# A change to a kernel

A Trainium2 kernel in raw Bass. Each change is traced through the code before it is run; then its result is given, and at the end why.

## The inputs

The reference program's inputs, by name, type and shape:

~~~text
x: float32 [32, 128, 128]
ctx_1024: float32 [32, 128, 128]
L0_xattn_Wq: float32 [128, 128]
L0_xattn_Wk: float32 [128, 128]
L0_xattn_Wv: float32 [128, 128]
L0_xattn_Wo: float32 [128, 128]
L0_xattn_bq: float32 [128]
L0_xattn_bk: float32 [128]
L0_xattn_bv: float32 [128]
L0_xattn_bo: float32 [128]
L0_ffn_gate_w: float32 [8, 128]
L0_ffn_w1: float32 [8, 512, 128]
L0_ffn_w2: float32 [8, 128, 512]
L1_xattn_Wq: float32 [128, 128]
L1_xattn_bq: float32 [128]
L1_xattn_Wk: float32 [128, 128]
L1_xattn_bk: float32 [128]
L1_xattn_Wv: float32 [128, 128]
L1_xattn_bv: float32 [128]
L1_xattn_Wo: float32 [128, 128]
L1_xattn_bo: float32 [128]
L1_ffn_Wr: float32 [8, 128]
L1_ffn_W1: float32 [8, 512, 128]
L1_ffn_b1: float32 [8, 512]
L1_ffn_W2: float32 [8, 128, 512]
L1_ffn_b2: float32 [8, 128]
L2_xattn_Wq1: float32 [16, 128, 8]
L2_xattn_Wk1: float32 [16, 128, 8]
L2_xattn_Wv1: float32 [16, 128, 8]
L2_xattn_bv1: float32 [16, 8]
L2_xattn_Wq2: float32 [16, 128, 8]
L2_xattn_Wk2: float32 [16, 128, 8]
L2_xattn_Wv2: float32 [16, 128, 8]
L2_xattn_bv2: float32 [16, 8]
L2_xattn_g1: float32 [128]
L2_xattn_be1: float32 [128]
L2_xattn_g2: float32 [128]
L2_xattn_be2: float32 [128]
L2_xattn_g3: float32 [128]
L2_xattn_be3: float32 [128]
L2_xattn_Wf1: float32 [128, 512]
L2_xattn_bf1: float32 [512]
L2_xattn_Wf2: float32 [512, 128]
L2_xattn_bf2: float32 [128]
L2_ffn_rW1: float32 [64, 128]
L2_ffn_rb1: float32 [64]
L2_ffn_ln_g: float32 [64]
L2_ffn_ln_b: float32 [64]
L2_ffn_rW2: float32 [8, 64]
L2_ffn_rb2: float32 [8]
L2_ffn_qW: float32 [8, 128, 128]
L2_ffn_qb: float32 [8, 128]
L2_ffn_kW: float32 [8, 128, 128]
L2_ffn_kb: float32 [8, 128]
L2_ffn_vW: float32 [8, 128, 128]
L2_ffn_vb: float32 [8, 128]
L2_ffn_oW: float32 [8, 128, 128]
L2_ffn_ob: float32 [8, 128]
L3_xattn_q_w: float32 [128, 128]
L3_xattn_q_b: float32 [128]
L3_xattn_k_w: float32 [128, 128]
L3_xattn_k_b: float32 [128]
L3_xattn_v_w: float32 [128, 128]
L3_xattn_v_b: float32 [128]
L3_xattn_o_w: float32 [128, 128]
L3_xattn_o_b: float32 [128]
L3_ffn_router_kernel_DE: float32 [128, 8]
L3_ffn_kernel_gating_EDF: float32 [8, 128, 256]
L3_ffn_kernel_up_EDF: float32 [8, 128, 256]
L3_ffn_kernel_down_EFD: float32 [8, 256, 128]
~~~

## The kernel

This version passes the check below. Parts that the changes do not touch are left out, as marked.

~~~python
from contextlib import ExitStack
import numpy as np
import concourse.bass as bass
from concourse import mybir
F32 = mybir.dt.float32
BF16 = mybir.dt.bfloat16
I32 = mybir.dt.int32
ALU = mybir.AluOpType
ACT = mybir.ActivationFunctionType
AX = mybir.AxisListType
P = 128
NSEQ = 32
NB = 2
STREAMS = 2
HALF = NSEQ // STREAMS
PAIRS = HALF // NB
# ... lines 17 to 19 left out
BANDS = 4
HB = H // BANDS
NE = 8
# ... lines 23 to 29 left out
CH = 4
CH3 = 2
STEPS = 14
HP = H // 2
HE = P // 2
# ... lines 35 to 50 stand in the diff
    "1000000000000000000022a43ab06b29b35ce83e44d6c2fec08a9c93e5b49d552c7fea39941c60f134d150a704bcb00708b7"
    "5148786043252444027ffe7d97301bf6dddb9d6d86e1adb7375b9836756f9ce7b3c4084a24bb5b3a580b9d35a9560d0b699c"
# ... lines 53 to 60 left out
STREAM_SIGNALS = [
# ... lines 62 to 77 left out
    "slots_ready",
    "e_summed",
# ... lines 80 to 85 stand in the diff
    "combined",
    "stored"]
SIGNALS = [f"{n}{s}" for n in STREAM_SIGNALS for s in range(STREAMS)] \
    + [f"{n}{i}" for n in ("filled", "taken") for i in range(8)] \
    + [f"{n}{s}_{i}" for n in ("expert_in", "last_in") for s in range(STREAMS) for i in range(SLOTS)] \
# ... lines 91 to 97 stand in the diff
    + [f"f1{c}" for c in range(CH)] + ["g1", "be1", "g2", "be2"] + [f"{n}{i}" for n in ("L0q", "L1q") for i in range(HB)]
ROWS = ["L0v", "L0o", "L1v", "L1o", "L2v1", "L2v2", "L3v", "L3o", "g1", "be1", "g2", "be2", "g3", "be3",
# ... lines 100 to 105 stand in the diff
    def next(self, name, k=1):
        self.n[name] = self.n.get(name, 0) + k
        return self.n[name]
    def new(self, name, value):
        if value <= self.seen.get(name, 0):
            return False
        self.seen[name] = value
        return True
class Banks:
    def __init__(self):
        self.turn, self.uses, self.fills = {}, [0] * 8, {}
# ... lines 117 to 122 left out
        self.fills[key] = (i, self.uses[i])
# ... lines 124 to 134 left out
def build(nc, A, out, totals):
    with ExitStack() as ctx:
        def sb(name, shape, dt=F32):
            return ctx.enter_context(nc.sbuf_tensor(name, shape, dt))
        def two(name, shape, dt=F32):
            return [sb(f"{name}{s}", shape, dt) for s in range(STREAMS)]
# ... lines 141 to 148 stand in the diff
        router = sb("router", [P, 3, NE])
        rw1 = sb("rw1", [P, P // 2])
        rw2 = sb("rw2", [P // 2, NE])
        cols = sb("cols", [P, len(COLS)])
        rows = sb("rows", [P, len(ROWS), P])
        rrow = sb("rrow", [P, 3, P // 2])
        rb2 = sb("rb2", [P, NE])
        ebias = sb("ebias", [NE, P])
        vbias = sb("vbias", [P, HP, NE])
        rope = sb("rope", [P, 2, P])
        ident = sb("ident", [P, P])
        identb = sb("identb", [P, 2, P], BF16)
        masks = sb("masks", [P, 4, MASK_COLS], BF16)
        countb = sb("countb", [P, 2, P], BF16)
        band = sb("band", [P, HB])
        tri = sb("tri", [P, NE, NE])
        region = sb("region", [P, NE])
# ... lines 166 to 176 stand in the diff
        qfs, kf = two("qfs", [P, 2, NT]), two("kf", [P, NT])
        qf, qs = ([qfs[s][:, i, :] for s in range(STREAMS)] for i in range(2))
        qb = two("qb", [P, NT], BF16)
        qm, km = two("qm", [P, HB, NT]), two("km", [P, HB, NT], BF16)
        vaug = two("vaug", [P, NB, H, D + 1])
        mx = two("mx", [P, NB, H], BF16)
        ex = two("ex", [P, BANDS, HB, P])
        oT = [two(f"oT{b}_", [P, 512]) for b in range(NB)]
# ... lines 185 to 187 left out
        logit, top, lex, wts = (two(n, [P, NB, NE]) for n in ("logit", "top", "lex", "wts"))
        lmax, lsum = two("lmax", [P, NB]), two("lsum", [P, NB])
        cmp1 = [hh_tok[s][:, 0, :].rearrange("p (b e f) -> p b e f", b=NB, e=NE) for s in range(STREAMS)]
        cmp2 = [hh_tok[s][:, 1, :].rearrange("p (b e f) -> p b e f", b=NB, e=NE) for s in range(STREAMS)]
# ... lines 192 to 211 stand in the diff
        last_back = [hid[s][:].rearrange("p a c n -> p (a c n)").rearrange("p (r b i f) -> p r b i f", b=NB, i=2, f=P)
                     for s in range(STREAMS)]
        eq = [[qm[s][:, 0:2, :], qm[s][:, 2:4, :], qfs[s][:]] for s in range(STREAMS)]
        ek = [two(f"ek{i}_", [P, NT]) for i in range(3)]
# ... lines 216 to 229 left out
        ek_bf16 = [[ek[i][s][:].bitcast(BF16)[:, 1::2] for i in range(3)] for s in range(STREAMS)]
        eq_bf16 = [[eq[s][i].rearrange("p i n -> p (i n)").bitcast(BF16)[:, 1::2].rearrange("p (i n) -> p i n", i=2)
# ... lines 232 to 238 stand in the diff
        mask_land = hid[0][:].rearrange("p a c n -> p (a c n)")
        masks_f32 = mask_land[:, 0:4 * MASK_COLS].rearrange("p (m k) -> p m k", m=4)
        earlier_f32 = mask_land[:, 4 * MASK_COLS:4 * MASK_COLS + P]
        x_dram = A["x"].rearrange("(s b) t f -> s t b f", b=HALF)
# ... lines 243 to 256 left out
        def chunk(c):
            return slice(c * P, (c + 1) * P)
# ... lines 259 to 261 left out
        def _(pe):
            w = Counts()
            pe.wait_ge(sem["first_weights_in"], 16 * n_first)
            pe.wait_ge(sem["consts_set"], CONSTS)
# ... lines 266 to 270 left out
            def filled(mm, *key):
                mm.then_inc(sem[f"filled{banks.fills[key][0]}"], 1)
# ... lines 273 to 276 left out
            def stream(s):
# ... lines 278 to 282 left out
                def turn_normed(k, idle, src=h_tok[s]):
# ... lines 284 to 286 left out
                    pe.wait_ge(sem[f"ln_ready{s}"], w.next(f"ln_ready{s}"))
# ... lines 288 to 306 left out
                def tail_turn(t):
                    pe.wait_ge(sem[f"tail_ready{s}"], w.next(f"tail_ready{s}"))
# ... lines 309 to 314 left out
                def ranks(t):
                    pe.wait_ge(sem[f"sent_ready{s}"], w.next(f"sent_ready{s}"))
# ... lines 317 to 323 left out
                def attend(k, mask, rot=False, tail=None):
# ... lines 325 to 336 left out
                    def scores(b, j):
                        if b == j == 0:
                            pe.wait_ge(sem[f"keys_ready{s}"], w.next(f"keys_ready{s}"))
                            pe.wait_ge(sem[f"queries_ready{s}"], w.next(f"queries_ready{s}"))
# ... lines 341 to 349 left out
                    def scores_t(b):
                        if b == 0 and rot:
                            pe.wait_ge(sem[f"split_ready{s}"], w.next(f"split_ready{s}"))
# ... lines 353 to 411 left out
                def attention(k, mask, q, value_out, rot=False, tail=None):
                    taken(*k, "hT")
                    project(k, "q", (q, hT[s]), *([(q + "s", hT[s])] if rot else []))
                    yield "q"
                    yield from attend(k, mask, rot, tail)
                    taken(*k, "oT", NB - 1)
                    turn(k, att_tok[s], "attT")
                    yield "att"
                    taken(*k, "attT")
                    by_token(k, "out", W(value_out), attT[s], P)
                    yield "out"
# ... lines 423 to 431 left out
                def mixture(k):
                    layer = k[2]
                    n_hid = CH3 if layer == 3 else CH
                    def turn_rows(t):
# ... lines 436 to 442 stand in the diff
                        taken(*k, "tT", t)
                        ps = open_bank("s1", *k, "h", t)
                        for c in range(CH):
                            mm = nc.tensor.matmul(ps[:, chunk(c)], expert[s][:, t % SLOTS, chunk(c)],
# ... lines 447 to 466 left out
                def gated_attention(k):
# ... lines 468 to 521 left out
                    def turn_mixed(p):
                        pe.wait_ge(sem[f"e_summed{s}"], w.next(f"e_summed{s}", NB))
# ... lines 524 to 530 left out
                    pe.wait_ge(sem[f"r_ready{s}"], w.next(f"r_ready{s}"))
# ... lines 532 to 538 left out
                    pe.wait_ge(sem[f"slots_ready{s}"], w.next(f"slots_ready{s}"))
# ... lines 540 to 543 left out
                    pe.wait_ge(sem[f"wts_ready{s}"], w.next(f"wts_ready{s}"))
# ... lines 545 to 596 left out
                for i in range(PAIRS):
                    tail = (s, i - 1, "B") if i else None
                    k = (s, i, "L1")
                    pe.wait_ge(sem[f"ctx_in{s}"], w.next(f"ctx_in{s}", 16))
# ... lines 601 to 616 left out
                for i in range(PAIRS):
# ... lines 618 to 630 left out
                    pe.wait_ge(sem[f"ctx_in{s}"], w.next(f"ctx_in{s}", 16))
# ... lines 632 to 679 left out
        def _(sp):
            w = Counts()
            def load_pair(s, i):
                sp.dma_start(x_tok[s][:, NB * i:NB * (i + 1), :], x_dram[s, :, NB * i:NB * (i + 1), :])\
                    .then_inc(sem[f"x_in{s}"], 16)
                sp.dma_start(c_st[s][:], c_dram[s, i]).then_inc(sem[f"c_in{s}"], 16)
            load_pair(0, 0)
            for dst, src in first_loads:
                sp.dma_start(dst[:], A[src]).then_inc(sem["first_weights_in"], 16)
            sp.dma_start(mask_land[:, 0:4 * MASK_COLS + P], A["masks"]).then_inc(sem["first_weights_in"], 16)
            sp.dma_start(wproj[:, 0:FIRST_PROJ, :], A["wproj"][:, 0:FIRST_PROJ, :]).then_inc(sem["first_weights_in"], 16)
# ... lines 691 to 693 left out
            for dst, src in loads:
                sp.dma_start(dst[:], A[src]).then_inc(sem["weights_in"], 16)
            sp.dma_start(wproj[:, FIRST_PROJ:, :], A["wproj"][:, FIRST_PROJ:, :]).then_inc(sem["weights_in"], 16)
# ... lines 697 to 707 stand in the diff
                    sp.wait_ge(sem[f"taken{i}"], n)
            plan_regs = [[[sp.alloc_register(f"plan{s}_{i}_{n}") for n in range(2 * BATCH)] for i in range(2)]
                         for s in range(STREAMS)]
# ... lines 711 to 721 stand in the diff
                    taken(*last_use, "v")
                    sp.dma_start(ctxT[s][:], ctx_kept[s][i]).then_inc(sem[f"ctx_in{s}"], 16)
                def mixture(k):
                    layer = k[2]
                    cols_ = MOE_COLS[layer]
                    sent_off = 16 * 2 * HALF * (sorted(MOE_COLS).index(layer) + 1)
                    def read_plan(t):
                        regs = plan_regs[s][t // BATCH % 2]
                        sp.load(regs, plan[s][0:1, t:t + BATCH, :].rearrange("p t i -> p (t i)"))
                        for n in range(BATCH):
                            at[t + n] = (sp.snap(regs[2 * n], min_val=0, max_val=MOE_ROWS - P),
                                         sp.snap(regs[2 * n + 1], min_val=0, max_val=(NE - 1) * P))
                    def load_expert(t):
                        sp.dma_start(expert[s][:, t % SLOTS, 0:cols_], A[f"moe{layer}"][bass.ds(at[t][1], P), :])\
                            .then_inc(sem[f"expert_in{s}_{t % SLOTS}"], 16)
# ... lines 737 to 745 stand in the diff
                    for t in range(EXPERTS_AHEAD):
                        load_expert(t)
                    sp.wait_ge(sem[f"scattered{s}"], sent_off)
# ... lines 749 to 753 left out
                    for n in range(TILES + 2):
                        yield "tile"
                        yield "tile"
                        if n >= 2:
# ... lines 758 to 770 stand in the diff
                    if i + 1 < PAIRS:
                        load_pair(s, i + 1)
                    if s == 0 and i == 0:
                        for part in range(CLEARINGS):
                            clear(0, part)
                    if s == 0 and i == 1:
                        for n in wf:
                            sp.dma_start(wf[n][:], A[n]).then_inc(sem["ffn_weights_in"], 16)
# ... lines 779 to 781 left out
                    yield from attention()
                sp.wait_ge(sem[f"ctx_kept{s}"], 16 * PAIRS)
# ... lines 784 to 800 stand in the diff
                                    "queries")
                    yield from ["gated unit"] * GATED_STEPS
# ... lines 803 to 805 left out
                    yield from idle("kv", "turn")
# ... lines 807 to 814 stand in the diff
            for s in range(STREAMS):
                sp.wait_ge(sem[f"stored{s}"], 16 * PAIRS)
        @block.gpsimd
        def _(pool):
            for s in range(STREAMS):
# ... lines 820 to 828 stand in the diff
            pool.wait_ge(sem["consts_set"], CONSTS)
            def stream(s):
                def root(which=0):
                    pool.wait_ge(sem[f"var_ready{s}"], w.next(f"var_ready{s}"))
                    nc.gpsimd.tensor_tensor(rstd[s][:, which, :], vare[s][:, which, :], power[:], ALU.pow)\
                        .then_inc(sem[f"rstd_ready{s}"], 1)
                def send(i, j):
                    if w.new(f"cleared{s}", 16 * CLEARINGS):
# ... lines 837 to 855 stand in the diff
                            send(tail, n - 7)
# ... lines 857 to 869 stand in the diff
                        send(PAIRS - 1, j)
# ... lines 871 to 881 stand in the diff
                        yield "router"
# ... lines 883 to 900 left out
                for i in range(PAIRS):
# ... lines 902 to 904 left out
                    yield "kv"
# ... lines 906 to 925 stand in the diff
                        root()
# ... lines 927 to 933 stand in the diff
                    yield from units(rooted=True)
# ... lines 935 to 941 left out
                    yield from gated_attention((s, i, "E"))
# ... lines 943 to 955 stand in the diff
        def _(act):
            w = Counts()
            act.wait_ge(sem["first_weights_in"], 16 * n_first)
            act.wait_ge(sem["consts_set"], CONSTS)
            def take(*key):
                i, n = banks.fills[key]
                if w.new(f"filled{i}", n):
                    act.wait_ge(sem[f"filled{i}"], n)
                return bank[i]
            def give(ins, *key):
                ins.then_inc(sem[f"taken{banks.fills[key][0]}"], 1)
            def stream(s):
# ... lines 968 to 1005 left out
                def gate_exp():
                    act.wait_ge(sem[f"router_in{s}"], w.next(f"router_in{s}"))
# ... lines 1008 to 1034 left out
                def attention(k, q, rot=False, tail=None, last_read=None):
                    queries(k, q, True, rot)
                    yield "q"
                    yield from attend(k, tail, last_read)
                    evacuate(attT[s][:], *k, "attT")
                    yield "att"
                    yield "out"
# ... lines 1042 to 1051 left out
                def mixture(k):
                    layer = k[2]
                    for n in range(TILES + 2):
# ... lines 1055 to 1057 left out
                        if 1 <= n <= TILES:
                            t = n - 1
                            ps = take(*k, "h", t)
                            to = t_hid[s][:, t % 2, :]
                            if layer == 0:
                                give(nc.scalar.activation(to, ps[:], ACT.Relu), *k, "h", t)
                            elif layer == 1:
                                for c in range(CH):
                                    at = 512 + CH * P + c
# ... lines 1067 to 1200 left out
        def _(dve):
            w = Counts()
            for i in (4, 5, 6, 7):
                nc.vector.memset(bank[i][:], 0.0).then_inc(sem["consts_set"], 1)
            dve.wait_ge(sem["first_weights_in"], 16 * n_first)
            nc.vector.tensor_copy(masks[:], masks_f32).then_inc(sem["consts_set"], 1)
            nc.vector.tensor_copy(countb[:, 0, :], earlier_f32).then_inc(sem["consts_set"], 1)
            nc.vector.tensor_copy(identb[:, 0, :], ident[:]).then_inc(sem["consts_set"], 1)
            nc.vector.tensor_scalar(identb[:, 1, :], ident[:], -1.0, None, ALU.mult).then_inc(sem["consts_set"], 1)
            nc.vector.memset(pad[:], 0.0).then_inc(sem["consts_set"], 1)
            dve.wait_ge(sem["consts_set"], CONSTS)
            def settle(ins):
                ins.then_inc(sem["dve_step"], 1)
                dve.wait_ge(sem["dve_step"], w.next("dve_step"))
            def take(*key):
                i, n = banks.fills[key]
                if w.new(f"filled{i}", n):
                    dve.wait_ge(sem[f"filled{i}"], n)
                return bank[i]
            def give(ins, *key):
                ins.then_inc(sem[f"taken{banks.fills[key][0]}"], 1)
# ... lines 1222 to 1228 left out
            def stream(s):
                h, hh = h_tok[s], hh_tok[s]
                gated_before, sent_before, stores = 0, 0, [0] * OUT_SLOTS
                def rows_of(i):
# ... lines 1233 to 1247 left out
                def normed(src, dst, gain=None, shift=None, relu=False, which=0):
                    dve.wait_ge(sem[f"rstd_ready{s}"], w.next(f"rstd_ready{s}"))
# ... lines 1250 to 1260 left out
                def turned(src, **kw):
                    normed(src, h, **kw).then_inc(sem[f"ln_ready{s}"], 1)
                    dve.wait_ge(sem[f"ln_ready{s}"], w.next(f"ln_ready{s}"))
                def turned_plain(src):
                    normed(src, src).then_inc(sem[f"ln_ready{s}"], 1)
                    dve.wait_ge(sem[f"ln_ready{s}"], w.next(f"ln_ready{s}"))
# ... lines 1267 to 1272 left out
                def tail_turned(t):
                    nonlocal sent_before
                    if w.new(f"scattered{s}", sent_before):
                        dve.wait_ge(sem[f"scattered{s}"], sent_before)
                    sent_before += 16 * 2 * NB
                    normed(rows_of(t[1]), tail_tok[s], which=1).then_inc(sem[f"tail_ready{s}"], 1)
# ... lines 1279 to 1287 left out
                def rotate(a):
                    a, t = b2(a[s][:]), b2(qs[s][:])
                    nc.vector.tensor_tensor(a, a, over_seqs(rope[:, 0, :]), ALU.mult)
                    settle(nc.vector.tensor_tensor(t, t, over_seqs(rope[:, 1, :]), ALU.mult))
# ... lines 1292 to 1298 stand in the diff
                                                                 x[:, b, :], ALU.mult, ALU.add)
                        if j == 0:
                            settle(ins)
                    ins.then_inc(sem[f"combined{s}"], 1)
                    dve.wait_ge(sem[f"combined{s}"], w.next(f"combined{s}"))
                def gates_in(k, bias=False, by_slot=False):
# ... lines 1305 to 1332 left out
                    else:
# ... lines 1334 to 1337 left out
                        dve.wait_ge(sem[f"sent_ready{s}"], w.next(f"sent_ready{s}"))
# ... lines 1339 to 1344 left out
                def gates_out():
                    dve.wait_ge(sem[f"router_exp{s}"], w.next(f"router_exp{s}"))
                    settle(nc.vector.tensor_tensor(wts[s][:], lex[s][:], top[s][:], ALU.mult))
                    return share(wts)
                def gates_again():
                    dve.wait_ge(sem[f"router_exp{s}"], w.next(f"router_exp{s}"))
                    settle(share(lex))
                    nc.vector.tensor_tensor(logit[s][:], lex[s][:], lsum[s][:].unsqueeze(2)
                                            .to_broadcast([P, NB, NE]), ALU.subtract).then_inc(sem[f"router_in{s}"], 1)
                def tail_rows(t):
                    i, n = t[1], 2 * NB
                    so_far = region[:] if i == 0 else count[s][:, (i - 1) % 2, n, :]
                    ps = take(*t, "ranks")[:, 0:(n + 1) * NE].rearrange("p (j e) -> p j e", e=NE)
                    settle_given(nc.vector.tensor_tensor(count[s][:, i % 2], ps, so_far.unsqueeze(1)
# ... lines 1359 to 1366 stand in the diff
                    blocks = picked[s][:, 0:2 * NB, :].rearrange("p (b i) e -> p b i e", b=NB)
                    settle(nc.vector.tensor_tensor(part[s][:], wts[s][:].unsqueeze(2).to_broadcast([P, NB, 2, NE]), blocks,
                                                   ALU.mult))
                    settle(nc.vector.tensor_reduce(slot_wts[s][:, t[1]], part[s][:], AX.X, ALU.add))
                def make_plan():
# ... lines 1372 to 1375 left out
                    before = plan_cmp[s][:, 0:NE, :]
# ... lines 1377 to 1384 left out
                    settle(nc.vector.tensor_reduce(tile_f[s][:, 1, :], plan_cmp[s], AX.X, ALU.max))
                    nc.vector.tensor_scalar(plan[s][:, :, 1], tile_f[s][:, 0, :], float(P), float(-P), ALU.mult, ALU.add)
                    settle(nc.vector.scalar_tensor_tensor(tile_f[s][:, 2, :], tile_f[s][:, 0, :], float(REGION),
                                                          tile_no[:, 1, :], ALU.mult, ALU.add))
# ... lines 1389 to 1406 stand in the diff
                    phase, i = pair
                    if phase == "A":
# ... lines 1409 to 1460 left out
                def attention(k, x, bias, rot=False, tail=None, coming=None):
                    w.next(f"queries_ready{s}")
                    if rot:
                        taken(*k, "q")
                        rotate(qf)
                        nc.vector.tensor_copy(qb[s][:], qf[s][:]).then_inc(sem[f"queries_ready{s}"], 1)
                    yield "q"
                    yield from attend(k, tail, coming, rot)
                    yield "unit"
                    settle(nc.vector.tensor_tensor(x[:], x[:], row(bias), ALU.add))
                    yield "att"
                    ps = take(*k, "out")
                    settle_given(nc.vector.tensor_tensor(x[:], x[:], b2(ps[:, 0:NT]), ALU.add), *k, "out")
                    norm(x, 1)
                    yield "out"
                def last_tail(t):
# ... lines 1477 to 1482 left out
                    tail_rows(t)
                    dve.wait_ge(sem[f"pos_ready{s}"], PAIRS * ("ABC".index(t[2]) + 1))
# ... lines 1485 to 1491 stand in the diff
                    layer = k[2]
                    for n in range(TILES + 2):
                        yield "tile"
                        if layer == 3 and 1 <= n <= TILES:
                            t = n - 1
                            ps = take(*k, "h", t)
                            dve.wait_ge(sem[f"silu_ready{s}"], w.next(f"silu_ready{s}"))
# ... lines 1499 to 1501 left out
                        if n >= 2:
# ... lines 1503 to 1505 left out
                            if w.new(i, stores[t % OUT_SLOTS]):
                                dve.wait_ge(sem[i], stores[t % OUT_SLOTS])
                            stores[t % OUT_SLOTS] += 16
                            to = t_out[s][:, t % OUT_SLOTS, :]
                            if layer == 1:
                                at = 512 + CH * P + CH
# ... lines 1512 to 1516 left out
                def gated_attention(k, x):
# ... lines 1518 to 1557 left out
                    dve.wait_ge(sem[f"wts_ready{s}"], w.next(f"wts_ready{s}"))
# ... lines 1559 to 1629 left out
                    settle_given(nc.vector.tensor_tensor(ebias[:], ebias[:], ps[0:NE, 0:P], ALU.add), "ebias")
                    nc.vector.memset(pad[:], 0.0).then_inc(sem["bias_in"], 1)
                yield "gather"
                for i in range(PAIRS):
# ... lines 1634 to 1645 left out
                    dve.wait_ge(sem[f"queries_ready{s}"], w.next(f"queries_ready{s}"))
# ... lines 1647 to 1705 left out
def laid_out(i):
# ... lines 1707 to 1771 left out
    a["masks"] = np.concatenate([np.where(m, 0.0, NEG) for m in allowed] + [earlier], 1).astype(np.float32)
    own = np.arange(P)[:, None] // D % NE == np.arange(NE)[None, :]
    a["vbias"] = np.where(own[:, None, :], pairs(f["L2_ffn_vb"]).T[:, :, None], 0.0).astype(np.float32)
    a["band"] = in_band.astype(np.float32)
# ... lines 1776 to 1781 stand in the diff
    return {n: np.ascontiguousarray(v) for n, v in a.items()}
def kernel(**inputs):
# ... lines 1784 to 1786 left out
    def program(totals):
        nc = bacc.Bacc("TRN2", target_bir_lowering=False, num_devices=1)
        A = {n: nc.dram_tensor(f"in_{n}", a.shape, mybir.dt.from_np(a.dtype), kind="ExternalInput").ap()
# ... lines 1790 to 1792 left out
    _, totals = program({})
# ... lines 1794 to 1797 left out
~~~

## The check

Each version is built for the chip and then run in the instruction-level simulator with its race detector on. The run must end, and the outputs must be finite and agree with the reference within bounds. A version can fail by a data race, a semaphore race, a deadlock, NaN or inf, wrong values, a read of memory that it has not written, or a refusal by the build. The simulator fills memory that was never written with NaN and refuses most reads of bytes that still belong to an earlier tile. The race detector takes semaphore waits and drains, with what follows from them, as order. Queue order serves between TensorE's matmuls and transposes, except in the row-tile case below; on another engine it does not order a compute instruction's write after an earlier compute instruction's read, whatever the distance. It also counts as data races, when nothing orders them, two engines on one PSUM bank and 32-partition quadrant, reads included; two matmuls from different row tiles of one tiling mode into one bank and quadrant; and two Pool instructions in which different Q7 cores both read or both write the same 16 partitions, the cores being counted from each operand's start partition. A wait on an engine's compute instruction covers its earlier compute instructions. Most reads of SBUF or PSUM bytes last written under another tensor's name are refused, padding included.

## Change 1, to the kernel above

~~~diff
--- before.py
+++ after.py
@@ -35,16 +35,17 @@
 GATED_STEPS = 5 * (HP + 3)
 REGION = HALF * P
 TILES = (2 * HALF * P - NE) // P + NE
-ZEROS = 512
+ROW = P + 1
 CLEARINGS = 4
-MOE_ROWS = -(-((NE - 1) * REGION + (TILES + 1) * P) // (CLEARINGS * ZEROS)) * CLEARINGS * ZEROS
+MOE_ROWS = -(-((NE - 1) * REGION + (TILES + 1) * P) // (CLEARINGS * 4 * P)) * CLEARINGS * 4 * P
 MAX_TILES = REGION // P
 BATCH = 4
 PLANNED = -(-TILES // BATCH) * BATCH
 MOE_COLS = {0: 512 + CH * P, 1: 512 + CH * P + CH + P, 3: 3 * CH3 * P}
+PLACES = len(MOE_COLS) * PAIRS * 2 * NB * P
 SLOTS = 5
 EXPERTS_AHEAD = 3
-ROW_SLOTS = 8
+ROW_SLOTS = 9
 ROWS_AHEAD = 6
 OUT_SLOTS = 4
 TURNS = (
@@ -80,6 +81,7 @@
     "sent_ready",
     "pos_ready",
     "scattered",
+    "copied",
     "plan_ready",
     "silu_ready",
     "gathered",
@@ -91,7 +93,7 @@
     + [f"rows_in{s}_{i}" for s in range(STREAMS) for i in range(ROW_SLOTS)] \
     + [f"rows_out{s}_{i}" for s in range(STREAMS) for i in range(OUT_SLOTS)] \
     + ["first_weights_in", "weights_in", "ffn_weights_in", "consts_set", "bias_in", "dve_step"]
-CONSTS = 20
+CONSTS = 17
 PROJ = ["L0q", "L0k", "L0v", "L0o", "L1q", "L1k", "L1v", "L1o", "L2q1", "L2k1", "L2v1", "L2q2", "L2k2",
         "L2v2", "L3q", "L3qs", "L3k", "L3ks", "L3v", "L3o"] + [f"E{m}{p}" for p in range(HP) for m in "qkvo"]
 COLS = ["L0q", "L0k", "L1q", "L1k", "L3q", "L3qs", "L3k", "L3ks"] + [f"E{m}{p}" for p in range(HP) for m in "qk"] \
@@ -100,6 +102,8 @@
         "bf2"]
 ROUTERS = {0: 0, 1: 1, 3: 2}
 FIRST_PROJ = 4
+def stores_of(slot):
+    return (TILES + OUT_SLOTS - 1 - slot) // OUT_SLOTS
 class Counts:
     def __init__(self):
         self.n, self.seen = {}, {}
@@ -141,8 +145,8 @@
         sem = {n: ctx.enter_context(nc.semaphore(n)) for n in SIGNALS}
         bank = [ctx.enter_context(nc.psum_tensor(f"bank{i}", [P, 512], F32)) for i in range(8)]
         banks = Banks()
-        sent = [nc.dram_tensor(f"sent{s}", (MOE_ROWS, P), F32, kind="Internal").ap() for s in range(STREAMS)]
-        answered = [nc.dram_tensor(f"answered{s}", (TILES * P, P), F32, kind="Internal").ap() for s in range(STREAMS)]
+        sent = [nc.dram_tensor(f"sent{s}", (MOE_ROWS, ROW), F32, kind="Internal").ap() for s in range(STREAMS)]
+        answered = [nc.dram_tensor(f"answered{s}", (PLACES + MOE_ROWS, P), F32, kind="Internal").ap() for s in range(STREAMS)]
         ctx_kept = [nc.dram_tensor(f"ctx_kept{s}", (PAIRS, P, NT), F32, kind="Internal").ap() for s in range(STREAMS)]
         wproj = sb("wproj", [P, len(PROJ), P])
         wf = {n: sb(n, [P, k]) for n, k in (("wf1", 512), ("wf2", CH * P))}
@@ -166,11 +170,12 @@
         tile_rows = sb("tile_rows", [P, NE, MAX_TILES])
         tile_no = sb("tile_no", [P, 2, PLANNED])
         power = sb("power", [P, NB])
-        zeros = sb("zeros", [P, ZEROS])
         pad = sb("pad", [P, 1])
         x_tok = two("x_tok", [P, HALF, P])
-        c_st = two("c_st", [P, NB, P])
-        h_tok, hh_tok, tail_tok = (two(n, [P, NB, P]) for n in ("h_tok", "hh_tok", "tail_tok"))
+        h_tok, hh_tok = (two(n, [P, NB, P]) for n in ("h_tok", "hh_tok"))
+        tail_rows_out = two("tail_rows_out", [P, NB, 2, ROW])
+        tail_tok = [tail_rows_out[s][:, :, 0, 0:P] for s in range(STREAMS)]
+        places = sb("places", [P, len(MOE_COLS), PAIRS, 2 * NB])
         ctxT, hT = two("ctxT", [P, NT]), two("hT", [P, NT])
         stats, mv = two("stats", [P, NB, 6]), two("mv", [P, 2, NB, 2])
         rstd, vare = two("rstd", [P, 2, NB]), two("vare", [P, 2, NB])
@@ -192,20 +197,19 @@
         picked = two("picked", [P, 2 * NB + 1, NE], BF16)
         count = two("count", [P, 2, 2 * NB + 1, NE])
         at_expert = two("at_expert", [P, 2 * NB, NE])
-        pos, pos_f = two("pos", [P, PAIRS, 2 * NB], I32), two("pos_f", [P, PAIRS, 2 * NB])
-        answer = two("answer", [P, PAIRS, 2 * NB], I32)
-        shift = two("shift", [P, NE])
+        pos, pos_f = two("pos", [P, PAIRS, 2 * NB], I32), two("pos_f", [P, 1, 2 * NB])
         slot_wts = two("slot_wts", [P, PAIRS, NB, 2])
         part = two("part", [P, NB, 2, NE])
         plan = two("plan", [P, PLANNED, 2], I32)
         used, begins = two("used", [P, NE]), two("begins", [P, NE])
         tile_f = two("tile_f", [P, 3, PLANNED])
-        pos_cmp = [oT[0][s][:, 0:PAIRS * 2 * NB * NE].rearrange("p (j e) -> p j e", e=NE) for s in range(STREAMS)]
         plan_cmp = [oT[0][s][:, 0:PLANNED * NE].rearrange("p (t e) -> p t e", e=NE) for s in range(STREAMS)]
         used_cmp = [oT[0][s][:, 0:NE * MAX_TILES].rearrange("p (e t) -> p e t", e=NE) for s in range(STREAMS)]
         expert = two("expert", [P, SLOTS, max(MOE_COLS.values())])
         back = two("back", [P, NB, 2, P])
-        t_rows = [ex[s][:, 2:4].rearrange("p u i f -> p (u i) f") for s in range(STREAMS)]
+        c_st = [back[s][:, :, 0, :] for s in range(STREAMS)]
+        t_rows = [ex[s][:].rearrange("p u i f -> p (u i f)")[:, 6 * P:6 * P + ROW_SLOTS * ROW]
+                  .rearrange("p (r f) -> p r f", f=ROW) for s in range(STREAMS)]
         t_turned = [qm[s][:, 2, :].rearrange("p (i f) -> p i f", f=P) for s in range(STREAMS)]
         t_out = [qm[s][:, 0:2, :].rearrange("p a (i f) -> p (a i) f", f=P) for s in range(STREAMS)]
         t_hid = [hid[s][:, :, 0:2, :].rearrange("p a c n -> p a (c n)") for s in range(STREAMS)]
@@ -232,7 +236,8 @@
                     for i in range(3)] for s in range(STREAMS)]
         first_loads = [(ident, "ident"), (band, "band"), (cols, "cols")]
         n_first = len(first_loads) + 3
-        loads = [(router, "router"), (rw1, "rw1"), (rw2, "rw2"), (rope, "rope"), (ebias, "ebias"), (vbias, "vbias")]
+        loads = [(router, "router"), (rw1, "rw1"), (rw2, "rw2"), (rope, "rope"), (ebias, "ebias"), (vbias, "vbias"),
+                 (places, "places")]
         spread = [(rrow, "rrow"), (rb2, "rb2"), (tri, "tri"), (region, "region"), (tile_rows, "tile_rows"),
                   (tile_no, "tile_no")]
         n_loads = len(loads) + len(spread) + 1
@@ -436,7 +441,7 @@
                         i = f"rows_in{s}_{t % ROW_SLOTS}"
                         pe.wait_ge(sem[i], w.next(i, 16))
                         ps = open_bank("g", *k, "tT", t)
-                        filled(nc.tensor.transpose(ps[:, 0:P], t_rows[s][:, t % ROW_SLOTS, :], ident[:]), *k, "tT", t)
+                        filled(nc.tensor.transpose(ps[:, 0:P], t_rows[s][:, t % ROW_SLOTS, 0:P], ident[:]), *k, "tT", t)
                     def first(t):
                         i = f"expert_in{s}_{t % SLOTS}"
                         pe.wait_ge(sem[i], w.next(i, 16))
@@ -697,11 +702,8 @@
             for dst, src in spread:
                 sp.dma_start(dst[:], A[src].unsqueeze(0).to_broadcast(list(dst.shape))).then_inc(sem["weights_in"], 16)
             def clear(s, part):
-                n = MOE_ROWS // ZEROS // CLEARINGS
-                sp.dma_start(sent[s].rearrange("(p r) f -> p (r f)", p=P).rearrange("p (k n) -> p k n", n=ZEROS)
-                             [:, part * n:(part + 1) * n, :], zeros[:].unsqueeze(1).to_broadcast([P, n, ZEROS]))\
-                    .then_inc(sem[f"cleared{s}"], 16)
-            sp.wait_ge(sem["consts_set"], CONSTS)
+                to, blank = (a.rearrange("(p q r) f -> p q (r f)", p=P, q=CLEARINGS)[:, part, :] for a in (sent[s], A["blank"]))
+                sp.dma_start(to, blank).then_inc(sem[f"cleared{s}"], 16)
             def taken(*key):
                 i, n = banks.fills[key]
                 if w.new(f"taken{i}", n):
@@ -711,11 +713,15 @@
             def stream(s):
                 def idle(*names):
                     yield from names
-                def units():
-                    yield from ["unit"] * STEPS
-                def attention():
+                def units(layer=None, coming=None):
+                    for n in range(STEPS):
+                        if n == 1 and coming is not None:
+                            sp.wait_ge(sem[f"combined{s}"], w.next(f"combined{s}"))
+                            fetch(layer, coming, back[s][:], f"gathered{s}")
+                        yield "unit"
+                def attention(layer=None, coming=None):
                     yield "q"
-                    yield from units()
+                    yield from units(layer, coming)
                     yield "att"
                     yield "out"
                 def context(i, *last_use):
@@ -737,9 +743,11 @@
                     def load_rows(t):
                         sp.dma_start(t_rows[s][:, t % ROW_SLOTS, :], sent[s][bass.ds(at[t][0], P), :])\
                             .then_inc(sem[f"rows_in{s}_{t % ROW_SLOTS}"], 16)
-                    def store_rows(t):
-                        sp.dma_start(answered[s][chunk(t), :], t_out[s][:, t % OUT_SLOTS, :])\
-                            .then_inc(sem[f"rows_out{s}_{t % OUT_SLOTS}"], 16)
+                    def answered_by(t):
+                        i = f"rows_out{s}_{t % OUT_SLOTS}"
+                        before = sorted(MOE_COLS).index(layer) * stores_of(t % OUT_SLOTS)
+                        if w.new(i, 16 * (before + t // OUT_SLOTS + 1)):
+                            sp.wait_ge(sem[i], 16 * (before + t // OUT_SLOTS + 1))
                     at = {}
                     sp.wait_ge(sem[f"plan_ready{s}"], w.next(f"plan_ready{s}"))
                     read_plan(0)
@@ -758,13 +766,19 @@
                             taken(*k, "y", n - 2)
                         if n + EXPERTS_AHEAD < TILES:
                             load_expert(n + EXPERTS_AHEAD)
-                        if n >= 2:
-                            store_rows(n - 2)
                         if n + ROWS_AHEAD < TILES:
+                            if n >= 3:
+                                answered_by(n - 3)
                             if (n + ROWS_AHEAD) % BATCH == 0:
                                 read_plan(n + ROWS_AHEAD)
                             load_rows(n + ROWS_AHEAD)
                         yield "tile"
+                    for t in range(TILES - OUT_SLOTS, TILES):
+                        answered_by(t)
+                def fetch(layer, i, dst, arrived):
+                    at = (sorted(MOE_COLS).index(layer) * PAIRS + i) * 2 * NB * P
+                    sp.dma_start(dst, answered[s][at:at + 2 * NB * P, :].rearrange("(b j p) f -> p b j f", b=NB, j=2))\
+                        .then_inc(sem[arrived], 16)
                 for i in range(PAIRS):
                     taken(s, i, "ctxT")
                     sp.dma_start(ctx_kept[s][i], ctxT[s][:]).then_inc(sem[f"ctx_kept{s}"], 16)
@@ -784,17 +798,20 @@
                 context(0, s, PAIRS - 1, "L0")
                 yield from idle("tail turn", "tail gate", "tail ranks")
                 yield from mixture((s, "M", 0))
+                fetch(0, 0, back[s][:], f"gathered{s}")
                 yield "gather"
                 for i in range(PAIRS):
                     context((i + 1) % PAIRS, s, i, "L1")
                     yield from idle("kv", "tail turn", "turn")
-                    yield from attention()
+                    yield from attention(0, i + 1 if i + 1 < PAIRS else None)
                 yield from idle("tail turn", "tail gate", "tail ranks")
                 yield from mixture((s, "M", 1))
+                sp.wait_ge(sem[f"combined{s}"], w.next(f"combined{s}"))
+                fetch(1, 0, back[s][:], f"gathered{s}")
                 yield "gather"
                 for i in range(PAIRS):
                     yield from idle("turn", "tail turn", "q")
-                    yield from units()
+                    yield from units(1, i + 1 if i + 1 < PAIRS else None)
                     yield from idle("kv", "turn", "q")
                     yield from units()
                     yield from idle("turn", "ffn", "ffn", "norm", "turn", "router", "router", "router", "gate", "slots",
@@ -807,8 +824,13 @@
                     yield from attention()
                 yield from idle("tail turn", "tail gate", "tail ranks")
                 yield from mixture((s, "M", 3))
+                sp.wait_ge(sem[f"combined{s}"], 2 * PAIRS)
+                for i in range(4):
+                    fetch(3, i, last_back[s][:, i], f"last_in{s}_{i}")
                 for i in range(PAIRS):
                     sp.wait_ge(sem[f"combined{s}"], 2 * PAIRS + i + 1)
+                    if i + 4 < PAIRS:
+                        fetch(3, i + 4, last_back[s][:, i % 4], f"last_in{s}_{i % 4}")
                     sp.dma_start(o_dram[s, i], x_tok[s][:, NB * i:NB * (i + 1), :]).then_inc(sem[f"stored{s}"], 16)
                     yield "last"
             follow([stream(s) for s in range(STREAMS)], names)
@@ -820,9 +842,6 @@
                 pool.memset(vaug[s][:], 1.0).then_inc(sem["consts_set"], 1)
                 pool.memset(ev[s][:], 1.0).then_inc(sem["consts_set"], 1)
                 pool.memset(picked[s][:], 0.0).then_inc(sem["consts_set"], 1)
-            pool.memset(zeros[:], 0.0).then_inc(sem["consts_set"], 1)
-            for s in range(STREAMS):
-                pool.memset(shift[s][:], 0.0).then_inc(sem["consts_set"], 1)
             pool.memset(power[:], -0.5).then_inc(sem["consts_set"], 1)
             pool.memset(countb[:, 1, :], 1.0).then_inc(sem["consts_set"], 1)
             w = Counts()
@@ -837,19 +856,23 @@
                         pool.wait_ge(sem[f"cleared{s}"], 16 * CLEARINGS)
                     if j == 0:
                         pool.wait_ge(sem[f"pos_ready{s}"], w.next(f"pos_ready{s}"))
+                        nc.gpsimd.tensor_copy(tail_rows_out[s][:, :, 1, 0:P], tail_tok[s]).then_inc(sem[f"copied{s}"], 1)
+                        pool.wait_ge(sem[f"copied{s}"], w.next(f"copied{s}"))
                     nc.gpsimd.indirect_dma_start(
                         sent[s][:], bass.IndirectOffsetOnAxis(ap=pos[s][:, i, j:j + 1], axis=0),
-                        tail_tok[s][:, j // 2, :], None).then_inc(sem[f"scattered{s}"], 16)
-                def fetch(i, j, dst, arrived):
+                        tail_rows_out[s][:, j // 2, j % 2, :], None).then_inc(sem[f"scattered{s}"], 16)
+                def answer(k, t):
+                    i, n = banks.fills[(*k, "y", t)]
+                    if w.new(f"taken{i}", n):
+                        pool.wait_ge(sem[f"taken{i}"], n)
+                    i = f"rows_in{s}_{t % ROW_SLOTS}"
+                    pool.wait_ge(sem[i], w.next(i, 16))
+                    places_of = t_rows[s][:, t % ROW_SLOTS, P:ROW].bitcast(I32)
                     nc.gpsimd.indirect_dma_start(
-                        dst[:, j // 2, j % 2, :], None, answered[s][:],
-                        bass.IndirectOffsetOnAxis(ap=answer[s][:, i, j:j + 1], axis=0)).then_inc(sem[arrived], 16)
-                def units(tail=None, coming=None, rooted=False, next_norm=False):
+                        answered[s][:], bass.IndirectOffsetOnAxis(ap=places_of, axis=0),
+                        t_out[s][:, t % OUT_SLOTS, :], None).then_inc(sem[f"rows_out{s}_{t % OUT_SLOTS}"], 16)
+                def units(tail=None, rooted=False, next_norm=False):
                     for n in range(STEPS):
-                        if coming is not None and 1 <= n <= 2 * NB:
-                            if n == 1:
-                                pool.wait_ge(sem[f"combined{s}"], w.next(f"combined{s}"))
-                            fetch(coming, n - 1, back[s], f"gathered{s}")
                         if next_norm and n == 4:
                             root()
                         if tail is not None and 7 <= n < 7 + 2 * NB:
@@ -857,13 +880,13 @@
                         if rooted and n == STEPS - 1:
                             root()
                         yield "unit"
-                def attention(tail=None, coming=None, next_norm=False):
+                def attention(tail=None, next_norm=False):
                     yield "q"
-                    yield from units(tail, coming, next_norm=next_norm)
+                    yield from units(tail, next_norm=next_norm)
                     yield "att"
                     root(1)
                     yield "out"
-                def end():
+                def end(layer):
                     yield "tail turn"
                     yield "tail gate"
                     for j in range(2 * NB):
@@ -871,11 +894,12 @@
                     yield "tail ranks"
                     yield "plan"
                     yield "answers"
-                    for n in range(3 * (TILES + 2)):
+                    for n in range(TILES + 2):
                         yield "tile"
-                    for i in range(OUT_SLOTS):
-                        rows_of = (TILES + OUT_SLOTS - 1 - i) // OUT_SLOTS
-                        pool.wait_ge(sem[f"rows_out{s}_{i}"], w.next(f"rows_out{s}_{i}", 16 * rows_of))
+                        yield "tile"
+                        if n >= 2:
+                            answer((s, "M", layer), n - 2)
+                        yield "tile"
                 def gated_attention(k):
                     root()
                     for n in range(3):
@@ -906,20 +930,15 @@
                     yield "turn"
                     yield "tail turn"
                     yield from attention(i - 1 if i else None, next_norm=i + 1 < PAIRS)
-                yield from end()
-                for j in range(2 * NB):
-                    fetch(0, j, back[s], f"gathered{s}")
+                yield from end(0)
                 yield "gather"
                 for i in range(PAIRS):
                     root()
                     yield "kv"
                     yield "tail turn"
                     yield "turn"
-                    yield from attention(i - 1 if i else None, i + 1 if i + 1 < PAIRS else None)
-                yield from end()
-                pool.wait_ge(sem[f"combined{s}"], w.next(f"combined{s}"))
-                for j in range(2 * NB):
-                    fetch(0, j, back[s], f"gathered{s}")
+                    yield from attention(i - 1 if i else None)
+                yield from end(1)
                 yield "gather"
                 for i in range(PAIRS):
                     if i == 0:
@@ -927,7 +946,7 @@
                     yield "turn"
                     yield "tail turn"
                     yield "q"
-                    yield from units(i - 1 if i else None, i + 1 if i + 1 < PAIRS else None, True)
+                    yield from units(i - 1 if i else None, True)
                     yield "kv"
                     yield "turn"
                     yield "q"
@@ -943,13 +962,8 @@
                     yield "kv"
                     yield "turn"
                     yield from attention(next_norm=i + 1 < PAIRS)
-                yield from end()
-                pool.wait_ge(sem[f"combined{s}"], 2 * PAIRS)
-                for i in range(PAIRS):
-                    if i >= 4:
-                        pool.wait_ge(sem[f"combined{s}"], 2 * PAIRS + i - 3)
-                    for j in range(2 * NB):
-                        fetch(i, j, last_back[s][:, i % 4], f"last_in{s}_{i % 4}")
+                yield from end(3)
+                for i in range(PAIRS):
                     yield "last"
             follow([stream(s) for s in range(STREAMS)], names)
         @block.scalar
@@ -1292,7 +1306,7 @@
                     settle(nc.vector.tensor_tensor(a, a, t, ALU.add))
                 def combine(i, src, arrived):
                     x = rows_of(i)
-                    dve.wait_ge(sem[arrived], w.next(arrived, 16 * 2 * NB))
+                    dve.wait_ge(sem[arrived], w.next(arrived, 16))
                     for j in range(2):
                         for b in range(NB):
                             ins = nc.vector.scalar_tensor_tensor(x[:, b, :], src[:, b, j, :], slot_wts[s][:, i, b, j:j + 1],
@@ -1359,8 +1373,10 @@
                                                          .to_broadcast([P, n + 1, NE]), ALU.add), *t, "ranks")
                     settle(nc.vector.tensor_tensor(at_expert[s][:], count[s][:, i % 2, 0:n, :], picked[s][:, 0:n, :],
                                                    ALU.mult))
-                    settle(nc.vector.tensor_reduce(pos_f[s][:, i, :], at_expert[s][:], AX.X, ALU.add))
-                    nc.vector.tensor_copy(pos[s][:, i, :], pos_f[s][:, i, :])\
+                    settle(nc.vector.tensor_reduce(pos_f[s][:, 0, :], at_expert[s][:], AX.X, ALU.add))
+                    nc.vector.tensor_copy(tail_rows_out[s][:].bitcast(I32)[:, :, :, P],
+                                          places[:, "ABC".index(t[2]), i, :].rearrange("p (b j) -> p b j", b=NB))
+                    nc.vector.tensor_copy(pos[s][:, i, :], pos_f[s][:, 0, :])\
                         .then_inc(sem[f"pos_ready{s}"], 1)
                 def tail_shares(t):
                     settle(gates_out())
@@ -1389,18 +1405,6 @@
                     nc.vector.scalar_tensor_tensor(plan[s][:, :, 0], tile_f[s][:, 1, :], float(-P), tile_f[s][:, 2, :],
                                                    ALU.mult, ALU.add).then_inc(sem[f"plan_ready{s}"], 1)
                     dve.wait_ge(sem[f"plan_ready{s}"], w.next(f"plan_ready{s}"))
-                def find_answers():
-                    all_pos = pos_f[s][:].rearrange("p i j -> p (i j)")
-                    n = PAIRS * 2 * NB
-                    settle(nc.vector.tensor_scalar(shift[s][:, 1:NE], used[s][:, 0:NE - 1], float(P), float(-REGION),
-                                                   ALU.mult, ALU.add))
-                    settle(nc.vector.tensor_tensor(pos_cmp[s], all_pos.unsqueeze(2).to_broadcast([P, n, NE]),
-                                                   region[:].unsqueeze(1).to_broadcast([P, n, NE]), ALU.is_ge))
-                    settle(nc.vector.tensor_tensor(pos_cmp[s], pos_cmp[s], shift[s][:].unsqueeze(1)
-                                                   .to_broadcast([P, n, NE]), ALU.mult))
-                    settle(nc.vector.tensor_reduce(tile_f[s][:, 0, 0:n], pos_cmp[s], AX.X, ALU.add))
-                    settle(nc.vector.tensor_tensor(answer[s][:].rearrange("p i j -> p (i j)"), all_pos,
-                                                   tile_f[s][:, 0, 0:n], ALU.add))
                 def next_of(phase, i):
                     return (phase, i + 1) if i + 1 < PAIRS else None
                 def come(pair):
@@ -1485,7 +1489,6 @@
                     yield "tail ranks"
                     make_plan()
                     yield "plan"
-                    find_answers()
                     tail_shares(t)
                     yield "answers"
                 def mixture(k):
@@ -1776,6 +1779,11 @@
     a["tri"] = (np.arange(NE)[None, :] < np.arange(NE)[:, None]).astype(np.float32)
     for n in (0, 1, 3):
         a[f"moe{n}"] = a[f"moe{n}"].reshape(NE * P, -1)
+    place = np.arange(len(MOE_COLS) * PAIRS * 2 * NB)[None, :] * P + np.arange(P)[:, None]
+    a["places"] = place.reshape(P, len(MOE_COLS), PAIRS, 2 * NB).astype(np.float32)
+    blank = np.zeros((MOE_ROWS, ROW), np.int32)
+    blank[:, P] = PLACES + np.arange(MOE_ROWS)
+    a["blank"] = blank.view(np.float32)
     a["region"] = (REGION * np.arange(NE)).astype(np.float32)
     a["tile_rows"] = (REGION * np.arange(NE)[:, None] + P * np.arange(MAX_TILES)[None, :]).astype(np.float32)
     a["tile_no"] = np.stack([np.arange(PLANNED), P * np.arange(PLANNED) - REGION]).astype(np.float32)
~~~

### Trace

1. The diff, in order.
- Constants: `ROW` = 129, `ZEROS` gone, `MOE_ROWS` rounds to 2048, new `PLACES`, `ROW_SLOTS` 9, signal `copied`, `CONSTS` 17, `stores_of`.
- DRAM: `sent` is 129 wide; `answered` has `PLACES + MOE_ROWS` rows.
- SBUF: `zeros`, `answer`, `shift`, `pos_cmp` removed; `tail_rows_out` and `places` new; `c_st` aliases `back[:, :, 0, :]`; `t_rows` re-cut from `ex`.
- TensorE: the transpose reads `0:P` of a slot.
- SP: `places` load; `clear` copies `blank`; the `consts_set` wait goes; `fetch` and `answered_by` arrive; `store_rows` goes.
- Pool: three memsets go; `send` copies and scatters 129-wide rows; `answer` scatters `t_out`; gathers and `rows_out` waits go.
- VectorE: `combine` waits 16 per fetch; `tail_rows` writes column P; `find_answers` goes.
- Host: `places`, `blank`.

2. Numbers. HALF = 16, PAIRS = 8, REGION = 2048, TILES = 4088 // 128 + 8 = 39. The numerator is 7·2048 + 40·128 = 19456; rounded up to 2048 it gives `MOE_ROWS` = 20480, as before. PLACES = 3·8·4·128 = 12288. `clear` splits 20480 rows as 128 × 4 × 40, a run of 5160 floats per partition. The signals grow by two `copied` and two `rows_in`. The `consts_set` increments drop by 1 + 2 = 3, matching 20 → 17.

3. Does `t_rows` fit in `ex`? The old view `ex[:, 2:4]` held `ROW_SLOTS` = 8 rows, so HB = 4 and `ex` has 2048 floats. The new view spans 768 to 768 + 9·129 = 1929, in bounds. Columns 768 to 1023 are newly taken from band 1. Whether another mixture buffer aliases them is in lines left out (216 to 229); the printed aliases use `qm`, `hid` and `oT`. SBUF shrinks overall: `zeros` (2 KiB) and `c_st` (2 × 1 KiB) go, `tail_rows_out` adds about 2 KiB, `places` 384 B.

4. The removed `sp.wait_ge(sem["consts_set"], CONSTS)`. It covered `zeros`, no longer read. SP's later writes into `hid` (`last_back`, overlapping `mask_land`) follow `combined` ≥ 16, a VectorE increment issued after VectorE's own mask copies. That wait covers them.

5. Slot reuse in `t_rows`. `load_rows(n + 6)` overwrites the slot of tile n − 3. Its readers are the transpose and the index read of `answer(n − 3)`. SP has waited `taken(*k, "y", n - 2)`, which follows the transposes, and `answered_by(n - 3)`. For n = 3, tile 9 lands in slot 0 after `rows_out_0` ≥ 16. For n = 20, layer 1: tile 17, slot 1, `stores_of(1)` = 10, wait 16·(10 + 4 + 1) = 240. Slots receive 10, 10, 10, 9 stores. The final loop waits for tiles 35 to 38. Each `rows_out` slot holds one DMA in flight, since the VectorE write of tile t + 4 waits for `stores[...]`. Pool issues `answer(n − 3)` one trip earlier, so no cycle forms. Across layers, the slots' last index reads are covered by the closing `answered_by`.

6. Index column. `places` is fp32; the copy into `bitcast(I32)[:, :, :, P]` converts to int32, exact below 12288. It carries no increment, but the next copy raises `pos_ready`, and a wait on an engine's compute instruction covers its earlier compute instructions. Does the write for pair i + 1 race with the scatters of pair i, which read column P? `tail_turned` waits `scattered` ≥ `sent_before` before writing the rows, and `tail_rows` for that pair follows it on VectorE. The Pool copy into `[:, :, 1, 0:P]` waits `pos_ready`, so it is covered too. All 129 columns of both halves are written before `send` reads them. Strided 4-byte writes on VectorE into SBUF are element-aligned.

7. Uniqueness of scatter targets. The Trainium skill, "DMA: Bandwidth & Descriptors", requires unique destination indices within one indirect DMA. Real rows carry distinct places; never-used rows carry `PLACES` + row from `blank`, up to 32767, inside the 32768 rows. `sent` is cleared once, so in layers 1 and 3 padding rows may carry stale places from an earlier layer. Those point into an earlier layer's region, already fetched, because places are offset by layer. Could two stale rows share a place? A place belongs to one layer and is written once, into one row, so distinct rows hold distinct places. Values are safe.

8. Do the scatters race each other on `answered`? Up to four `answer` DMAs name `answered[s][:]` as destination with different semaphores and no mutual wait. The passing `send` scatters into `sent[s][:]` four at a time without waits, which shows the detector accepts disjoint indirect writes; the indices here are disjoint unless two planned tiles load the same `sent` rows. The 20480 rows allow for (TILES + 1)·P beyond the seventh region. From the printed plan lines, row = e·REGION + P·t − REGION − P·begin, which grows with t, so spare tiles run on past the last expert's rows and are distinct. A full region could not overlap the next.

9. Stale-place writes against earlier fetches. A layer-1 scatter may write rows that `fetch(0, i, ...)` read. That fetch raised `gathered`, VectorE waited for it in `combine`, and the scatter waits `taken` of "y", given later. If VectorE gives it, the order is direct; line 1503 onward shows VectorE handling `t_out`. Ordered.

10. `c_st` inside `back`. `load_pair` writes `c_st` only in the first phase, `fetch(0, 0, back...)` comes after the whole mixture 0, whose `plan_ready` wait follows all first-phase work. Both go under the name `back`. The fetch writes all of `back` before `combine` reads it.

11. `combined` counts on SP. Layer-1 phase: seven `w.next` waits, 1 to 7, then 8 before `fetch(1, 0)`. Next phase: 9 to 15. Then the literal 16. These are the values Pool used, at the same step n = 1 of the first `units`. Each fetch into `back` follows the previous `combine`, so `gathered` has one DMA in flight, and `combine` now waits 16 per fetch. Last phase: `fetch(3, i + 4)` into slot i % 4 follows `combined` ≥ 17 + i, the old 2·PAIRS + (i + 4) − 3. The fetch layout `(b j p)` matches place = ((layer·8 + i)·4 + 2b + j)·128 + p, and `"ABC".index` matches `sorted(MOE_COLS).index`.

12. Pool's new waits. `answer` reads `banks.fills[(*k, "y", t)]`, filled while the TensorE block was traced earlier. The `taken` wait has the value SP used for `store_rows`. Can `taken` pass n unordered? The bank's next fill only follows that give; extra increments leave the wait satisfied. The `rows_in` wait on Pool counts 16 per use; the next load on that slot waits for this very answer. The Pool copy `tensor_copy(tail_rows_out[..1..], tail_tok)` has both operands at partition 0, and `copied` orders it before the scatter.

13. NaN or build concerns. Small int32 patterns viewed as fp32 are subnormals, finite, moved only by DMA; the transpose excludes column P. `blank` rows give zero activations as `zeros` did. `places_of` is a contiguous `[P, 1]` int32 view. The DRAM-to-DRAM clear has matching shapes, and `send` waits for `cleared` ≥ 64.

14. No fault is certain on the printed lines. The possible ones, in order: a race on `ex` columns 768 to 1023 or on the concurrent scatters into `answered`, then a builder objection to the 129-wide indirect rows. The riskiest new access is the index read from `t_rows` by `answer`, against the reload of its slot, closed by `answered_by(n - 3)` with nine slots. The version is expected to pass.

Verdict before the run: it passes the check (chance of passing: 66 in 100).

### Result

The version passed the check.

## Why change 1 passed

A near version failed with a data race:

~~~text
RaceCondition: Single-core race (core 0)
WRITE(answered0) without proper synchronization with prior op WRITE(answered0) that updates rows_out0_1 to 144, but this WRITE only waited on rows_out0_1 >= 128. Both are SDMA packets (numbered per (queue, engine) ring, over the whole run, in the order their producers registered them): prior is packets on SWDGE queue 0 (qPoolDynamic) engines 0,1,2,3,4,5,6,7,8,9,10,11,12,13,14,15 (#93 on engine 0); current is packets on SWDGE queue 0 (qPoolDynamic) engines 0,1,2,3,4,5,6,7,8,9,10,11,12,13,14,15 (#100 on engine 0): the two DMAs spray these bytes over their engines differently (or the simulator do [cut]
[cut]
~~~

From that version to this one (the hunks that bear on the fault; 4 others are left out):

~~~diff
--- before.py
+++ after.py
@@ -44,4 +43,5 @@
 PLANNED = -(-TILES // BATCH) * BATCH
 MOE_COLS = {0: 512 + CH * P, 1: 512 + CH * P + CH + P, 3: 3 * CH3 * P}
+PLACES = len(MOE_COLS) * PAIRS * 2 * NB * P
 SLOTS = 5
 EXPERTS_AHEAD = 3
@@ -147,5 +147,5 @@
         banks = Banks()
         sent = [nc.dram_tensor(f"sent{s}", (MOE_ROWS, ROW), F32, kind="Internal").ap() for s in range(STREAMS)]
-        answered = [nc.dram_tensor(f"answered{s}", (1 + len(MOE_COLS) * PAIRS * 2 * NB * P, P), F32, kind="Internal").ap() for s in range(STREAMS)]
+        answered = [nc.dram_tensor(f"answered{s}", (PLACES + MOE_ROWS, P), F32, kind="Internal").ap() for s in range(STREAMS)]
         ctx_kept = [nc.dram_tensor(f"ctx_kept{s}", (PAIRS, P, NT), F32, kind="Internal").ap() for s in range(STREAMS)]
         wproj = sb("wproj", [P, len(PROJ), P])
@@ -704,9 +703,6 @@
                 sp.dma_start(dst[:], A[src].unsqueeze(0).to_broadcast(list(dst.shape))).then_inc(sem["weights_in"], 16)
             def clear(s, part):
-                n = MOE_ROWS * ROW // P // ZEROS // CLEARINGS
-                sp.dma_start(sent[s].rearrange("(p r) f -> p (r f)", p=P).rearrange("p (k n) -> p k n", n=ZEROS)
-                             [:, part * n:(part + 1) * n, :], zeros[:].unsqueeze(1).to_broadcast([P, n, ZEROS]))\
-                    .then_inc(sem[f"cleared{s}"], 16)
-            sp.wait_ge(sem["consts_set"], CONSTS)
+                to, blank = (a.rearrange("(p q r) f -> p q (r f)", p=P, q=CLEARINGS)[:, part, :] for a in (sent[s], A["blank"]))
+                sp.dma_start(to, blank).then_inc(sem[f"cleared{s}"], 16)
             def taken(*key):
                 i, n = banks.fills[key]
@@ -781,5 +777,5 @@
                         answered_by(t)
                 def fetch(layer, i, dst, arrived):
-                    at = 1 + (sorted(MOE_COLS).index(layer) * PAIRS + i) * 2 * NB * P
+                    at = (sorted(MOE_COLS).index(layer) * PAIRS + i) * 2 * NB * P
                     sp.dma_start(dst, answered[s][at:at + 2 * NB * P, :].rearrange("(b j p) f -> p b j f", b=NB, j=2))\
                         .then_inc(sem[arrived], 16)
@@ -1785,6 +1780,9 @@
     for n in (0, 1, 3):
         a[f"moe{n}"] = a[f"moe{n}"].reshape(NE * P, -1)
-    place = 1 + np.arange(len(MOE_COLS) * PAIRS * 2 * NB)[None, :] * P + np.arange(P)[:, None]
+    place = np.arange(len(MOE_COLS) * PAIRS * 2 * NB)[None, :] * P + np.arange(P)[:, None]
     a["places"] = place.reshape(P, len(MOE_COLS), PAIRS, 2 * NB).astype(np.float32)
+    blank = np.zeros((MOE_ROWS, ROW), np.int32)
+    blank[:, P] = PLACES + np.arange(MOE_ROWS)
+    a["blank"] = blank.view(np.float32)
     a["region"] = (REGION * np.arange(NE)).astype(np.float32)
     a["tile_rows"] = (REGION * np.arange(NE)[:, None] + P * np.arange(MAX_TILES)[None, :]).astype(np.float32)
~~~

The exposed place is the scatter in `answer`. Several indirect DMAs into `answered[s][:]` can be in flight, each on its own `rows_out` slot, and Pool waits only on `taken` and `rows_in` before issuing one. No semaphore orders them against each other, so they are safe only while no two rows carry the same index in column P.

In the near version `clear` filled `sent` from `zeros`, and places began at `1 +`. In layer 0 every padding row therefore carried index 0, and tiles with padding all wrote row 0 of `answered`. The message matches: two SWDGE writes to `answered0`, the earlier raising `rows_out0_1` to 144, the later ordered only after 128. The earlier is likely the ninth store on slot 1, tile 33 of layer 0; the later is not named, and the shared row is inferred.

Here `blank[:, P] = PLACES + np.arange(MOE_ROWS)` gives each unused row its own target, 12288 to 32767, inside `PLACES + MOE_ROWS` rows.

The rule comes from the message: overlapping DMA writes need proper synchronization between them, such as a wait on the earlier one's semaphore. The Trainium skill, "DMA: Bandwidth & Descriptors", also asks for unique indices within one scatter. The printed `fetch` began at row 1, so row 0 was likely never read; harm on a chip is not run.

The trace in hindsight. Steps 7 and 8 decided it: `blank` makes padding indices distinct, so the unordered scatters touch disjoint rows.

Step 8 is loose in one detail, since it does not define e. It prints the row as "e·REGION + P·t − REGION − P·begin". By `plan[s][:, :, 1]` = `tile_f[0]`·P − P, `tile_f[0]` is the expert's number plus one, so that form holds only with e counted from 1; with e counted from 0 the row is e·REGION + P·t − P·`tile_f[1]`.

Step 8 also leaned on the passing `send` and on left-out plan lines. Steps 3, 9, 10 and 12 rested on left-out lines. The pass settles, for the simulator and these inputs, the doubts of step 14: `ex` columns 768 to 1023, the concurrent scatters and the 129-wide rows.

To carry over. When a gather becomes an indirect scatter whose indices travel with the rows, check what index the padding rows carry. Scatters in flight on different semaphores must not share a destination row, not even a dump row.
